# A change to a kernel

A Trainium2 kernel in raw Bass. Each change is traced through the code before it is run; then its result is given, and at the end why.

## The inputs

From the reference program:

~~~python
kernel_name = 'mk_gnn_ffn_d1_gnn_r8_cb85c2'
~~~

The reference program's inputs, by name, type and shape:

~~~text
x: float32 [384, 1024]
src: int32 [6144]
dst: int32 [6144]
edge_type_5: int32 [6144]
L0_gnn_edge_type_weights: float32 [4]
L0_gnn_wq: float32 [1024, 1024]
L0_gnn_bq: float32 [1024]
L0_gnn_wk: float32 [1024, 1024]
L0_gnn_bk: float32 [1024]
L0_gnn_wv: float32 [1024, 1024]
L0_gnn_bv: float32 [1024]
L0_gnn_wiq: float32 [1024, 1024]
L0_gnn_biq: float32 [1024]
L0_gnn_wik: float32 [1024, 1024]
L0_gnn_bik: float32 [1024]
L0_gnn_wiv: float32 [1024, 1024]
L0_gnn_biv: float32 [1024]
L0_gnn_wo: float32 [1024, 1024]
L0_gnn_bo: float32 [1024]
L0_ffn_q_w: float32 [1024, 1024]
L0_ffn_k_w: float32 [1024, 1024]
L0_ffn_v_w: float32 [64, 1024, 128]
L0_ffn_o_w: float32 [64, 128, 1024]
L0_ffn_sel_v_w: float32 [64, 1024]
L0_ffn_sel_o_w: float32 [64, 1024]
L0_ffn_route_scale: float32 [1]
~~~

## The kernel

This version passes the check below. Parts that the changes do not touch are left out, as marked.

~~~python
import concourse.bass as bass
from concourse import mybir
from contextlib import ExitStack
P = 128
N = 384
NT = N // P
D = 1024
KT = D // P
HALF = D // 2
EDGES = 6144
CHUNKS = EDGES // P
GD = 64
PAIRS = D // P
FH = 8
FE = 8
GROUPS = 2 * FH
EPS = 1e-5
GNN_SCALE = 1.0 / 8.0
FFN_SCALE = float(P) ** -0.5
# ... lines 20 to 27 stand in the diff
LANE = 32
DIRECT = SLOTS
# ... lines 30 to 35 stand in the diff
    yield "v", 0, 1
    for h in range(FH):
        yield "q", h
        yield "k", h
# ... lines 40 to 57 left out
PLACE = {name: U_HEAD + 1 + n for n, name in enumerate(laid_out())}
UNITS = U_HEAD + 1 + len(PLACE)
R = {name: U_HEAD + n for n, name in enumerate(ring_order())}
PLACE["router",] = U_HEAD
U_ROUTER = R["router",]
assert U_HEAD % RING == 2 and U_ROUTER == U_HEAD + 1
# ... lines 64 to 69 stand in the diff
LB = 5
VF = ((2, 3, 4), (0, 1, 2))
SF = TF = (5, 6, 7)
YF = ((3, 4), (5, 6))
# ... lines 74 to 76 left out
PIECE = CHUNKS // PAIRS
# ... lines 78 to 96 left out
class Tally:
    def __init__(self, sem):
        self.sem, self.n, self.turns = sem, 0, 0
# ... lines 100 to 102 left out
    def value(self):
        return self.turns + self.n
    def enter(self, turn, per_turn):
        self.start, self.per_turn = self.n, per_turn
        self.turns = turn * per_turn
    def leave(self, turns):
        assert self.n - self.start == self.per_turn, (self.n - self.start, self.per_turn)
        self.n, self.turns = self.start + self.per_turn * turns, 0
def gnn_switch_kernel(nc, x_in, units, biases, bo, edge_type_weights, route_scale, edge_cols, src_row, dst_row, out):
# ... lines 112 to 115 left out
    with ctx:
        def sb(name, shape, dt):
            return ctx.enter_context(nc.sbuf_tensor(name, shape, dt))
        def sem(name):
            return ctx.enter_context(nc.semaphore(name))
        w_raw = sb("w_raw", [P, RING, D], fp32)
        w_hi = sb("w_hi", [P, RING, D], f32r)
        w_lo = sb("w_lo", [P, RING, D], f32r)
        hT_hi, hT_lo = sb("hT_hi", [P, KT, N], f32r), sb("hT_lo", [P, KT, N], f32r)
        large_at = (nc.sbuf_base + 31) // 32 * 32
        large = sb("large", [P, 6 * KT * N], f32r)
        late = nc.alloc_sbuf_tensor_at("late", [P, 6 * KT * N], fp32, offset=large_at)
        qT_hi, qT_lo, kT_hi, kT_lo, vT_hi, vT_lo = (
            large[:, a * KT * N:(a + 1) * KT * N].rearrange("p (k n) -> p k n", k=KT) for a in range(6))
        oT_hi, oT_lo = hT_hi, hT_lo
        o_raw = late[:, 0:FE * D].rearrange("p (e n) -> p e n", e=FE)
        copied = late[:, FE * D:(FE + COPY_BUFS) * D].rearrange("p (b n) -> p b n", b=COPY_BUFS)
        q2_hi, q2_lo = sb("q2_hi", [P, N], f32r), sb("q2_lo", [P, N], f32r)
        k2_hi, k2_lo = sb("k2_hi", [P, N], f32r), sb("k2_lo", [P, N], f32r)
        v2_hi, v2_lo = sb("v2_hi", [P, NT, P], f32r), sb("v2_lo", [P, NT, P], f32r)
        pT_hi, pT_lo = sb("pT_hi", [P, NT, N], f32r), sb("pT_lo", [P, NT, N], f32r)
# ... lines 137 to 142 stand in the diff
        spare = mask8[:, 1:3, :].rearrange("p t n -> p (t n)")
        hot_row = spare[:, 0:384].bitcast(bf16).rearrange("p (c n) -> p c n", c=6)
        hot_tile = spare[:, 384:432].bitcast(bf16).rearrange("p (c n) -> p c n", c=6)
        in_tile = spare[:, 464:512].rearrange("p (c n) -> p c n", c=6)
        chosen = spare[:, 544:640].bitcast(bf16).rearrange("p (t g) -> p t g", t=NT)
        scratch = sb("scratch", [P, 6144], fp32)
        normed = scratch[:, 3072:6144].rearrange("p (t d) -> p t d", t=NT)
        rows = scratch[:, 0:2 * PIECE * P].bitcast(int32).rearrange("p (a n) -> p a n", a=2)
        same = scratch[:, 3072:3072 + PIECE * (PIECE + 1) * P // 4].bitcast(bf16)
# ... lines 152 to 160 stand in the diff
        gated = scratch[:, 4224:4992].rearrange("p (b n) -> p b n", b=2)
        context = scratch[:, 4992:4992 + N]
        v_sum = scratch[:, 5376:5376 + N].rearrange("p (t d) -> p t d", t=NT)
        y_rows = [scratch[:, a * D:(a + 1) * D] for a in range(4)]
        slots = scratch[:, 0:SLOTS * P].rearrange("p (a d) -> p a d", a=SLOTS)
        best = scratch[:, 5760:6048].rearrange("p (a g) -> p a g", a=6)
        tile_of = scratch[:, 6048:6096]
        place_of = scratch[:, 6096:6144]
# ... lines 169 to 171 left out
        bias = sb("bias", [P, 6, KT], fp32)
        edge = sb("edge", [P, 3, CHUNKS], int32)
        key = sb("key", [P, CHUNKS], fp32)
        dup = scratch[:, 4416:4416 + CHUNKS]
# ... lines 176 to 179 left out
        weight = scratch[:, 4480:4480 + CHUNKS]
# ... lines 181 to 210 left out
        bank = [psum(f"bank{i}", 512) for i in range(3)]
# ... lines 212 to 220 left out
        hi_ready, unit_used = sem("hi_ready"), sem("unit_used")
# ... lines 222 to 230 left out
        qkv_hi_done, qkv_lo_done = sem("qkv_hi_done"), sem("qkv_lo_done")
        rows_landed, keys_made = sem("rows_landed"), sem("keys_made")
        diagonal_ready, no_edge_landed = sem("diagonal_ready"), sem("no_edge_landed")
        picks_made, cells_ready = sem("picks_made"), sem("cells_ready")
        edge_landed, edges_landed, mask_landed = sem("edge_landed"), sem("edges_landed"), sem("mask_landed")
        etw_abs_ready, etw_exp, etw_log = sem("etw_abs_ready"), sem("etw_exp"), sem("etw_log")
# ... lines 237 to 243 stand in the diff
        pair_out = sem("pair_out")
        oT_hi_done, oT_lo_done, bo_added = sem("oT_hi_done"), sem("oT_lo_done"), sem("bo_added")
        router_exp, router_back, gates_ready = sem("router_exp"), sem("router_back"), sem("gates_ready")
# ... lines 247 to 267 left out
        def out_part(table, n):
            return table[:, n // 2 * 2:n // 2 * 2 + 2, n % 2 * HALF:(n % 2 + 1) * HALF]
        def stage(i):
            if i < 3:
                return y_rows[(3, 1, 2)[i]]
            return x[:, i - 3, :] if i < 6 else y_more[:, i - 6, :]
        def turned(g):
            return bank[(7, 6)[g]][:]
        def by_halves(tile, banks_of):
            return tile.rearrange("p (b g n) -> p b g n", g=2, n=GD)[:, 0:BLOCKS, banks_of, :]
        def from_bank(b):
            return bank[b][:].rearrange("p (b n) -> p b n", n=GD)
# ... lines 280 to 288 left out
        def _(sp):
# ... lines 290 to 293 left out
            for f in range(2):
                cols = slice(f * HALF, (f + 1) * HALF)
# ... lines 296 to 305 left out
            for t, others in enumerate((slice(1, 3), slice(0, 3, 2), slice(0, 2))):
                sp.dma_start(mask_blocks[:, t, others, :],
                             no_edge.unsqueeze(1).to_broadcast([P, 2, P])).then_inc(no_edge_landed, 16)
            for s in range(RING):
                sp.wait_ge(lo_ready[s], 1)
                sp.dma_start(w_raw[:, s, :], units[RING + s]).then_inc(raw_landed[s], 16)
# ... lines 312 to 322 stand in the diff
            sp.wait_ge(zeros_ready, 1)
            sp.dma_start(sums_dram[N:2 * N, :].rearrange("(p r) d -> p (r d)", p=P).rearrange("p (c d) -> p c d", d=P),
# ... lines 325 to 331 stand in the diff
            def load_unit(*name):
                r = R[name]
                sp.wait_ge(lo_ready[r % RING], r // RING)
# ... lines 335 to 345 left out
            for u in range(U_HEAD // RING * RING, U_HEAD):
# ... lines 347 to 377 left out
            def load_sums(n):
# ... lines 379 to 381 left out
                dst = x[:, n, :] if n < NT else y_rows[n - NT]
                sp.dma_start(dst, sums_dram[n * P:(n + 1) * P, :]).then_inc(sums_landed[n % NT], 16)
# ... lines 384 to 390 left out
            for f in range(2):
                for t in range(NT):
                    sp.wait_ge(out_added, 2 * NT + NT * f + t + 1)
                    sp.dma_start(out_tiles[:, t, f * HALF:(f + 1) * HALF],
                                 x[:, t, f * HALF:(f + 1) * HALF]).then_inc(out_stored, 16)
            sp.wait_ge(out_stored, 16 * 2 * NT)
        @block.gpsimd
        def _(pool):
# ... lines 399 to 412 left out
            def make_lo(u, s):
                pool.wait_ge(hi_ready, u + 1)
                pool.tensor_tensor(w_lo[:, s, :], w_raw[:, s, :], w_hi[:, s, :].bitcast(fp32),
                                   ALU.subtract).then_inc(lo_ready[s], 1)
            def scatter(cells, values, landed):
                pool.indirect_dma_start(out=mask_dram, out_offset=bass.IndirectOffsetOnAxis(ap=cells, axis=0),
                                        in_=values, in_offset=None, bounds_check=N * N - 1,
# ... lines 420 to 432 left out
            make_lo(0, 0)
            pool.wait_ge(picks_made, 4)
            make_lo(2, 2)
            make_lo(3, 0)
# ... lines 437 to 442 left out
            for j in range(PAIRS):
                pool.wait_ge(cells_ready, j + 1)
                if j > 0:
                    pool.wait_ge(edges_landed, 16 * PIECE * j)
# ... lines 447 to 454 stand in the diff
            pool.iota(row_i[:], pattern=[[1, 1]], base=0, channel_multiplier=1).then_inc(ffn_consts, 1)
            for c in range(6):
                pool.memset(block_of[:, c:c + 1], float(c - 8)).then_inc(ffn_consts, 1)
# ... lines 458 to 464 stand in the diff
            rstds_of(1, 0, NT)
            pool.wait_ge(lo_ready[1], R["v", 0, 1] // RING + 1)
            make_lo(U_ROUTER + 1, 0)
            def lo_of(*name):
# ... lines 469 to 471 left out
                pool.tensor_tensor(w_lo[:, s, :], w_raw[:, s, :], w_hi[:, s, :].bitcast(fp32),
                                   ALU.subtract).then_inc(lo_ready[s], 1)
            def scatter_rows(h, k, t):
# ... lines 475 to 482 left out
                pool.indirect_dma_start(out=slots_dram, out_offset=bass.IndirectOffsetOnAxis(ap=slot_of[:, c:c + 1], axis=0),
                                        in_=gated_rows[:, k, t, :], in_offset=None, bounds_check=SLOT_TILES - 1,
                                        oob_is_err=False).then_inc(gated_rows_landed, 16)
            def add_rows(h, i):
# ... lines 487 to 497 left out
                pool.indirect_dma_start(out=sums_dram, out_offset=bass.IndirectOffsetOnAxis(ap=row_of[:, h, i:i + 1], axis=0),
# ... lines 499 to 531 left out
        def _(act):
# ... lines 533 to 536 left out
            for dst, src in ((etw[:], edge_type_weights.partition_broadcast(P)), (bias[:], biases),
                             (rs[:], route_scale.partition_broadcast(P))):
                act.dma_start(dst, src).then_inc(consts_landed, 16)
            def hi_at(base, step, per):
                first, turn = base
                u = first + step
                s = u % RING
                landed = 16 * (u // RING + 1)
                act.wait_ge(raw_landed[s], turn * (16 * per // RING) + landed)
                act.wait_ge(unit_used, turn * per + (u - (RING - 1)))
                act.activation(w_hi[:, s, :], w_raw[:, s, :], ACT.Copy).then_inc(hi_ready, 1)
            def hi_fixed(u, fresh=False):
                s = u % RING
                act.wait_ge(raw_landed[s], 16 * (u // RING + 1))
                if not fresh:
                    act.wait_ge(unit_used, u - (RING - 1))
                act.activation(w_hi[:, s, :], w_raw[:, s, :], ACT.Copy).then_inc(hi_ready, 1)
            def normalise(turn, t):
                act.wait_ge(shift_ready, turn * NT + t + 1)
                act.activation(normed[:, t, :], x[:, t, :], ACT.Identity, scale=rstd[:, t:t + 1],
                               bias=shift[:, t:t + 1]).then_inc(normed_ready, 1)
            def first_hT_hi(t, f):
                act.wait_ge(normed_T, 2 * t + f + 1)
                act.activation(whole_to(hT_hi, t, f), whole_from(t, f), ACT.Copy).then_inc(hT_hi_done, 1)
            def hT_his(t):
                for f in range(2):
                    n = 2 * t + f
                    act.wait_ge(normed_T, LN_STEPS + n + 1)
                    act.activation(hT_hi[:, :, t * P + f * GD:t * P + (f + 1) * GD], from_bank(LN_BANKS[n]),
                                   ACT.Copy).then_inc(hT_hi_done, 1)
# ... lines 567 to 572 left out
            hi_fixed(0, fresh=True)
# ... lines 574 to 576 left out
            hi_fixed(1, fresh=True)
# ... lines 578 to 582 left out
            act.activation(etw_abs[:], w8[:], ACT.Ln, bias=1.0).then_inc(etw_log, 1)
            hi_fixed(2, fresh=True)
            with act.Fori(0, PAIRS) as j:
                act.wait_ge(keys_made, j + 1)
                load_rows(j + 1)
                for i, dst in enumerate((qT_hi, kT_hi, vT_hi)):
                    act.wait_ge(unit_used, j * 3 + i + 1)
# ... lines 590 to 610 stand in the diff
            def exp_of(pair, head):
                act.wait_ge(max_ready, pair * 2 + head + 1)
                for t in range(NT):
# ... lines 614 to 650 stand in the diff
            hT_his(0)
            hi_fixed(U_HEAD)
            normalise(1, 1)
            hi_fixed(R["v", 0, 1])
            hT_his(1)
            hi_fixed(U_ROUTER)
            normalise(1, 2)
            hT_his(2)
            hi_fixed(R["q", 0])
            act.wait_ge(unit_used, U_ROUTER + 1)
            act.activation(route[:, 0].rearrange("p g e -> p (g e)"), bank[RF][:, 0:N], ACT.Exp,
                           scale=-1.0).then_inc(router_exp, 1)
            hi_fixed(R["k", 0])
            def f_hi_of(dst, b, done, need):
                act.wait_ge(unit_used, need)
                act.activation(dst[:], bank[b][:, 0:N], ACT.Copy).then_inc(done, 1)
            def f_exp_of(head):
                if head > 1:
                    act.wait_ge(y_landed[0], landed(head - 1))
                for t in range(NT):
                    act.wait_ge(f_max, head * NT + t + 1)
                    act.activation(F[:, t, :], bank[SF[t]][:, 0:N], ACT.Exp, bias=neg_mx[:, t:t + 1],
                                   scale=FFN_SCALE, accum_out=row_sum[:, t:t + 1]).then_inc(f_exp, 1)
            def fv_hi_of(head):
                act.wait_ge(v_gated, head * 6 + 6)
                act.activation(v2_hi[:], v_sum, ACT.Copy).then_inc(fv_hi_done, 1)
            def f_pT_hi_of(head, banks=TF):
                for g in range(2):
                    act.wait_ge(f_probs_T, head * NT + g + 1)
                    act.activation(by_halves(pT_hi[:].rearrange("p m n -> p (m n)"), g), from_bank(banks[g]),
                                   ACT.Copy).then_inc(f_pT_hi, 1)
                act.wait_ge(f_probs_T, head * NT + NT)
                act.activation(pT_hi[:, NT - 1, N - P:N], bank[banks[2]][:, 0:P], ACT.Copy).then_inc(f_pT_hi, 1)
            def context_of(head):
                act.wait_ge(f_context, head + 1)
                act.activation(context, bank[context_bank(head)][:, 0:N], ACT.Copy).then_inc(context_ready, 1)
            def hi_ring(*name):
# ... lines 688 to 690 left out
                act.wait_ge(unit_used, r - (RING - 1))
                act.activation(w_hi[:, s, :], w_raw[:, s, :], ACT.Copy).then_inc(hi_ready, 1)
# ... lines 693 to 700 left out
            def copy_out(h, m):
# ... lines 702 to 707 left out
                act.activation(copied[:, m % COPY_BUFS, :], late[:, bass.ds(copy_value[m // 2], D)],
                               ACT.Copy).then_inc(copied_act, 1)
# ... lines 710 to 713 left out
            def gcT_of(h):
                act.wait_ge(slots_T, 2 * h + 1)
                act.activation(by_halves(gcT[:].rearrange("p a n -> p (a n)"), 0),
                               turned(0).rearrange("p (b n) -> p b n", n=GD), ACT.Copy).then_inc(gcT_act, 1)
            def y_out(h, i, f):
# ... lines 719 to 725 left out
                act.activation(stage(i)[:, f * HALF:(f + 1) * HALF], bank[YF[i % 2][f]][:],
                               ACT.Copy).then_inc(y_act, 1)
            def gc_hi_of(e):
                act.wait_ge(gated_T, e + 1)
                act.activation(hT_hi[:, e, :], bank[1 + e % 2][:, 0:N], ACT.Copy).then_inc(gc_hi_done, 1)
# ... lines 731 to 788 left out
        def _(dve):
# ... lines 790 to 836 left out
            def make_lo(turn, s):
                dve.wait_ge(hi_ready, turn * RING + (s + 1))
                dve.tensor_tensor(w_lo[:, s, :], w_raw[:, s, :], w_hi[:, s, :].bitcast(fp32),
                                  ALU.subtract).then_inc(lo_ready[s], 1)
            make_lo(0, 1)
            def qkv_lo_of(j, i, dst, hi):
                dve.wait_ge(qkv_hi_done, j * 3 + i + 1)
                dve.scalar_tensor_tensor(dst[:, j, :], bank[i][:, 0:N], bias[:, i, bass.ds(j, 1)],
                                         hi[:, j, :].bitcast(fp32), ALU.add, ALU.subtract).then_inc(qkv_lo_done, 1)
# ... lines 846 to 849 left out
            def repeats(j, first, end):
                dve.wait_ge(keys_made, j + 1)
                for c in range(first, end):
                    at, wide = j * PIECE + c, (PIECE - c) * P
# ... lines 854 to 887 left out
            make_lo(1, 1)
            qkv_lo_of(0, 2, vT_lo, vT_hi)
            with dve.Fori(1, PAIRS) as j:
                step.enter(j - 1, PIECE)
                key_row(j)
                make_lo(j, 2)
                add_bo(j)
                repeats(j, 0, 2)
                qkv_lo_of(j, 0, qT_lo, qT_hi)
                repeats(j, 2, PIECE)
                cells_of(j)
                qkv_lo_of(j, 1, kT_lo, kT_hi)
                make_lo(j + 1, 1)
                qkv_lo_of(j, 2, vT_lo, vT_hi)
            step.leave(PAIRS - 1)
            make_lo(PAIRS, 2)
            def split_lo(dst, src, hi, b, done):
                if b is None:
                    dve.tensor_tensor(dst, src, hi.bitcast(fp32), ALU.subtract).then_inc(done, 1)
                else:
                    dve.scalar_tensor_tensor(dst, src, b, hi.bitcast(fp32), ALU.add, ALU.subtract).then_inc(done, 1)
            def max_of(pair, head):
                for t in range(NT):
                    c = NT * head + t
                    dve.wait_ge(scores_done, pair * 6 + 2 * t + head + 1)
# ... lines 913 to 920 left out
            def norm_of(pair, head):
                cs = slice(NT * head, NT * head + NT)
                dve.wait_ge(exp_done, pair * 6 + NT * head + NT)
                step.add(dve.reciprocal(inv_sum[:, cs], row_sum[:, cs]))
                settled()
# ... lines 926 to 963 stand in the diff
            dve.wait_ge(unit_used, U_WO + 4)
            for t in range(NT):
                add_gnn(0, t)
            dve.wait_ge(out_added, NT)
            for t in range(NT):
                layer_stats(t, 0)
            make_lo((U_WO + 7) // RING, 1)
            for t in range(NT):
                if t < NT - 1:
                    dve.wait_ge(tile_done, t + 1)
                else:
                    dve.wait_ge(unit_used, U_WO + 8)
# ... lines 976 to 979 left out
                if t == 1:
                    hT_los(0)
                    make_lo(U_HEAD // RING, U_HEAD % RING)
            for t in range(1, NT):
                hT_los(t)
                if t == 1:
                    dve.wait_ge(hi_ready, U_ROUTER + 1)
                    dve.tensor_tensor(w_lo[:, 1, :], w_raw[:, 1, :], w_hi[:, 1, :].bitcast(fp32),
# ... lines 988 to 1153 left out
            def gate_values(head, g, need):
                dve.wait_ge(unit_used, need)
# ... lines 1156 to 1208 left out
            def copy_out(h, m):
# ... lines 1210 to 1215 left out
                dve.tensor_copy(copied[:, m % COPY_BUFS, :], late[:, bass.ds(copy_value[m // 2], D)]).then_inc(copied_dve, 1)
# ... lines 1217 to 1242 left out
            def gcT_of(h):
                dve.wait_ge(slots_T, 2 * h + 2)
                dve.tensor_copy(by_halves(gcT[:].rearrange("p a n -> p (a n)"), 1),
                                turned(1).rearrange("p (b n) -> p b n", n=GD)).then_inc(gcT_dve, 1)
            def y_out(h, i):
# ... lines 1248 to 1252 left out
                dve.tensor_copy(stage(i)[:, HALF:D], bank[YF[i % 2][1]][:]).then_inc(y_dve, 1)
# ... lines 1254 to 1262 left out
            def add_out_tile(f, t, banks):
                dve.tensor_tensor(x[:, t, f * HALF:(f + 1) * HALF], bank[banks[t]][:, 0:HALF],
                                  x[:, t, f * HALF:(f + 1) * HALF], ALU.add).then_inc(out_added, 1)
            def add_out(f, need, banks):
                dve.wait_ge(unit_used, need)
# ... lines 1268 to 1336 left out
            def gc_lo_of(e):
                dve.wait_ge(gc_hi_done, e + 1)
                split_lo(hT_lo[:, e, :], bank[1 + e % 2][:, 0:N], hT_hi[:, e, :], None, gc_lo_done)
# ... lines 1340 to 1358 left out
            for t in range(NT):
                if t < NT - 1:
                    dve.wait_ge(tile_done, NT - 1 + t + 1)
                else:
                    dve.wait_ge(unit_used, R["d", 7] + 1)
                add_out_tile(1, t, OF_LAST[1])
        @block.tensor
        def _(pe):
            def three(dst, a_hi, a_lo, b_hi, b_lo, first, last):
                pe.matmul(dst, a_hi, b_hi, start=first, stop=False)
                pe.matmul(dst, a_hi, b_lo, start=False, stop=False)
                return pe.matmul(dst, a_lo, b_hi, start=False, stop=last)
# ... lines 1371 to 1383 stand in the diff
                    c = slice(kk * HALF, (kk + 1) * HALF)
                    if kk and second_half:
                        pe.wait_ge(*second_half)
                    for t in range(NT):
                        tok = slice(t * P, (t + 1) * P)
                        k = 2 * i + kk
                        if third and t == 2 and k == 0:
                            pe.wait_ge(*third)
                        last = three(bank[banks[t]][:, 0:HALF], a_hi[:, k, tok], a_lo[:, k, tok], w_hi[:, s, c],
                                     w_lo[:, s, c], k == 0, k == KT - 1)
                last.then_inc(unit_used, 1)
            def closing_row_unit(u, banks, a_hi, a_lo):
                s = unit_ready(0, u)
                for t in range(NT):
                    tok = slice(t * P, (t + 1) * P)
                    for kk in range(2):
                        c = slice(kk * HALF, (kk + 1) * HALF)
                        k = 6 + kk
                        last = three(bank[banks[t]][:, 0:HALF], a_hi[:, k, tok], a_lo[:, k, tok], w_hi[:, s, c],
                                     w_lo[:, s, c], False, k == KT - 1)
                    last.then_inc(unit_used if t == NT - 1 else tile_done, 1)
            def turn(dst, src):
                return pe.transpose(dst, src, ident[:])
            def turn_by_halves(banks, blocks, done):
                for i, block in enumerate(blocks):
                    for g in range(2):
                        rows = slice(g * GD, (g + 1) * GD)
                        last = pe.transpose(banks[g][:, i * GD:(i + 1) * GD], block[rows, :], ident[rows, rows])
                        if i == len(blocks) - 1:
# ... lines 1413 to 1416 left out
            def first_normed_turns(t):
# ... lines 1418 to 1421 left out
                for f in range(2):
                    for k in range(4):
                        last = turn(bank[FIRST_BANKS[2 * t + f]][:, k * P:(k + 1) * P],
                                    normed[:, t, (4 * f + k) * P:(4 * f + k + 1) * P])
                    last.then_inc(normed_T, 1)
            def normed_turns(t):
                pe.wait_ge(normed_ready, 1 + t + 1)
                turn_by_halves((bank[LN_BANKS[2 * t]], bank[LN_BANKS[2 * t + 1]]),
                               [normed[:, t, k * P:(k + 1) * P] for k in range(KT)], normed_T)
# ... lines 1431 to 1439 left out
            for k in range(KT):
                pe.matmul(bank[0][:, 0:N], w_hi[:, 0, k * P:(k + 1) * P], hT_hi[:, k, :], start=k == 0, stop=False)
            unit_ready(0, 0)
            for k in range(KT):
                pe.matmul(bank[0][:, 0:N], w_lo[:, 0, k * P:(k + 1) * P], hT_hi[:, k, :], start=False, stop=False)
            pe.wait_ge(hT_lo_done, LN_STEPS)
            for k in range(KT):
                last = pe.matmul(bank[0][:, 0:N], w_hi[:, 0, k * P:(k + 1) * P], hT_lo[:, k, :], start=False,
                                 stop=k == KT - 1)
            last.then_inc(unit_used, 1)
            for i in range(1, 3):
                column_unit(0, i, bank[i], hT_hi, hT_lo)
            with pe.Fori(1, PAIRS) as j:
# ... lines 1453 to 1462 stand in the diff
                            p = slice(GD * head, GD * head + GD)
                            last = pe.matmul(bank[NT * head + t][:, 0:N], a[p, tok], b[p, :], start=n == 0,
                                             stop=n == 2)
                            if n == 2:
                                last.then_inc(scores_done, 1)
            def probs_block(head, n):
                return S[:, NT * head + n % NT, n // NT * P:(n // NT + 1) * P]
            def last_probs_of(pair, head, group):
                pe.wait_ge(norm_done, pair * 6 + NT * head + NT)
                turn(bank[NT * group + 2][:, 0:P], probs_block(head, BLOCKS)).then_inc(probs_T, 1)
# ... lines 1473 to 1519 stand in the diff
            pe.wait_ge(max_ready, PAIRS * 2)
# ... lines 1521 to 1527 stand in the diff
            first_probs_of(1, 0)
            project(2)
            attend(PAIRS - 1)
            project(3, (oT_lo_done, PAIRS))
            project(4)
            for t in range(NT):
                tok = slice(t * P, (t + 1) * P)
                if t == NT - 1:
                    normed_turns(0)
                for k in range(2, KT):
                    u = U_WO + 4 + k // 2
                    s = unit_ready(0, u) if t == 0 and k % 2 == 0 else u % RING
                    c = slice(k % 2 * HALF, (k % 2 + 1) * HALF)
                    last = three(bank[WO_BANKS[1][t]][:, 0:HALF], oT_hi[:, k, tok], oT_lo[:, k, tok], w_hi[:, s, c],
                                 w_lo[:, s, c], False, k == KT - 1)
                    if t == NT - 1 and k % 2:
                        last.then_inc(unit_used, 1)
                if t < NT - 1:
                    last.then_inc(tile_done, 1)
            def first_values_of(i, t):
                r = R["v", 0, i]
                s = unit_ready(0, r)
                pe.wait_ge(hT_lo_done, LN_STEPS + 2 * t + 2)
                tok = slice(t * P, (t + 1) * P)
                for kk in range(2):
                    c = slice(kk * HALF, (kk + 1) * HALF)
                    k = 2 * i + kk
                    last = three(bank[VF[0][t]][:, 0:HALF], hT_hi[:, k, tok], hT_lo[:, k, tok], w_hi[:, s, c],
                                 w_lo[:, s, c], k == 0, False)
                if t == NT - 1:
                    last.then_inc(unit_used, 1)
# ... lines 1559 to 1566 left out
            column_unit(0, U_ROUTER, bank[RF], hT_hi, hT_lo)
# ... lines 1568 to 1576 left out
            def f_scores_of(head):
                pe.wait_ge(fq_lo_done, head + 1)
                pe.wait_ge(fk_lo_done, head + 1)
                for t in range(NT):
                    tok = slice(t * P, (t + 1) * P)
                    three(bank[SF[t]][:, 0:N], q2_hi[:, tok], q2_lo[:, tok], k2_hi[:], k2_lo[:], True,
                          True).then_inc(f_scores, 1)
            def f_probs_of(head, banks=TF):
                pe.wait_ge(f_norm, head * NT + NT)
                blocks = [F[:, n % NT, n // NT * P:(n // NT + 1) * P] for n in range(BLOCKS + 1)]
                turn_by_halves((bank[banks[0]], bank[banks[1]]), blocks[:BLOCKS], f_probs_T)
                turn(bank[banks[2]][:, 0:P], blocks[BLOCKS]).then_inc(f_probs_T, 1)
# ... lines 1589 to 1720 left out
            def dense_unit(n):
# ... lines 1722 to 1724 left out
                for kk in range(2):
                    k = 2 * i + kk
                    c = slice(kk * HALF, (kk + 1) * HALF)
                    if f == 0:
                        pe.wait_ge(gc_lo_done, k + 1)
                    for t in range(NT):
                        if n == 0 and kk == 0 and t == 1:
                            pe.wait_ge(y_act, act_rows(SLOTS * (FH - 1)))
                            pe.wait_ge(y_dve, dve_rows(SLOTS * (FH - 1)))
                        tok = slice(t * P, (t + 1) * P)
                        last = three(bank[OF_LAST[f][t]][:, 0:HALF], hT_hi[:, k, :][:, tok], hT_lo[:, k, :][:, tok],
                                     w_hi[:, s, c], w_lo[:, s, c], k == 0, k == KT - 1)
                    if kk:
                        last.then_inc(unit_used, 1)
# ... lines 1739 to 1743 left out
            s = unit_ready(0, R["d", 7])
            for t in range(NT):
                tok = slice(t * P, (t + 1) * P)
                for kk in range(2):
                    c = slice(kk * HALF, (kk + 1) * HALF)
                    last = three(bank[OF_LAST[1][t]][:, 0:HALF], hT_hi[:, 6 + kk, :][:, tok], hT_lo[:, 6 + kk, :][:, tok],
                                 w_hi[:, s, c], w_lo[:, s, c], False, kk == 1)
                last.then_inc(unit_used if t == NT - 1 else tile_done, 1)
def kernel(**inputs):
# ... lines 1753 to 1758 left out
    def column_units(w):
        o = w.shape[0] // P
        return w.reshape(o, P, KT, P).transpose(0, 3, 2, 1).reshape(o, P, D)
    def row_units(w):
        o = w.shape[1] // HALF
        return w.reshape(4, 2, P, o, HALF).transpose(3, 0, 2, 1, 4).reshape(o * 4, P, D)
    def by_turns(*lots):
        return np.stack(lots, axis=1).reshape(-1, P, D)
# ... lines 1767 to 1774 stand in the diff
    for h in range(FH):
        lots.append(row_units(v_w[h]))
        if h:
            lots.append(row_units(o_w[h - 1]))
        if h < FH - 1:
            lots += [q[h + 1:h + 2], k[h + 1:h + 2]]
    lots.append(row_units(o_w[FH - 1]))
    arrays = {
        "x": a["x"],
        "units": np.concatenate(lots),
        "biases": np.stack([g[n].reshape(KT, P).T for n in ("bq", "bk", "bv", "biq", "bik", "biv")], axis=1),
# ... lines 1786 to 1788 left out
        "edge_cols": np.stack([a[n].reshape(CHUNKS, P).T for n in ("src", "dst", "edge_type_5")], axis=1),
        "src_row": np.concatenate([a["src"], a["src"][:PIECE * P]]).reshape(PAIRS + 1, PIECE * P),
        "dst_row": np.concatenate([a["dst"], a["dst"][:PIECE * P]]).reshape(PAIRS + 1, PIECE * P),
# ... lines 1792 to 1801 left out
~~~

## The check

Each version is built for the chip and then run in the instruction-level simulator with its race detector on. The run must end, and the outputs must be finite and agree with the reference within bounds. A version can fail by a data race, a semaphore race, a deadlock, NaN or inf, wrong values, a read of memory that it has not written, or a refusal by the build. The simulator fills memory that was never written with NaN and refuses most reads of bytes that still belong to an earlier tile.

## Change 1, to the kernel above

~~~diff
--- before.py
+++ after.py
@@ -20,8 +20,9 @@
 NO_EDGE = -(2.0 ** 120)
 RING = 3
 BLOCKS = NT * NT - 1
-U_PAIR = 3 * PAIRS
-U_WO = U_PAIR + 3 * PAIRS
+U_VAL = 3 * PAIRS
+U_WO = U_VAL + 3 * PAIRS
+BEFORE_TURNS = 5
 U_HEAD = U_WO + 8
 SLOTS = 8
 SLOT_TILES = SLOTS * P
@@ -30,6 +31,10 @@
 COPIES = 15
 COPY_BUFS = 10
 EXPERTS = 24
+def value_block(i):
+    return U_VAL + i + (2 if i == 7 else 0)
+def pair_unit(pair, which):
+    return U_VAL + (8 if pair else 7) + 2 * pair + which
 def ring_order():
     yield "v", 0, 0
     yield "router",
@@ -64,6 +69,7 @@
 FIRST_BANKS = (6, 7, 3, 4, 5, 2)
 LN_BANKS = (6, 7, 3, 4, 5, 0)
 WO_BANKS = ((3, 4, 5), (0, 1, 2))
+VALUE_BANKS = ((5, 6, 7), (0, 1, 2))
 LN_STEPS = 2 * NT
 RF = 1
 RB = 6
@@ -137,6 +143,8 @@
         gcT = sb("gcT", [P, 2, HALF], fp32)
         y_more = sb("y_more", [P, 2, D], fp32)
         x = sb("x", [P, NT, D], fp32)
+        values = (y_more[:].rearrange("p a d -> p (a d)")[:, 0:NT * HALF].rearrange("p (t d) -> p t d", t=NT),
+                  late[:, 4 * KT * N:4 * KT * N + NT * HALF].rearrange("p (t d) -> p t d", t=NT))
         mask8 = sb("mask8", [P, NT, N], fp32)
         no_edge = mask8[:].rearrange("p t n -> p (t n)")[:, D:D + P]
         gates = mask8[:, 0, :].rearrange("p (t g) -> p t g", t=NT)
@@ -152,9 +160,7 @@
         later = scratch[:, 2304:2304 + PIECE * P]
         picked = scratch[:, 5424:5424 + 4 * CHUNKS].rearrange("p (k c) -> p k c", k=4)
         S = scratch[:, 0:6 * N].rearrange("p (t n) -> p t n", t=6)
-        v2T = scratch[:, 5760:5760 + N]
         pT = scratch[:, 3072:5376].rearrange("p (a m n) -> p a m n", a=2, m=NT)
-        v2 = scratch[:, 5376:5760].rearrange("p (t d) -> p t d", t=NT)
         route = scratch[:, 0:3072].rearrange("p (a g e) -> p a g e", a=8, e=FE)
         F = scratch[:, 3072:3072 + NT * N].rearrange("p (t n) -> p t n", t=NT)
         gated_rows = scratch[:, 4224:4992].rearrange("p (k t d) -> p k t d", k=2, t=NT)
@@ -237,7 +243,7 @@
         dve_step = sem("dve_step")
         q2_hi_done, q2_lo_done, k2_hi_done, k2_lo_done = (sem("q2_hi_done"), sem("q2_lo_done"), sem("k2_hi_done"),
                                                           sem("k2_lo_done"))
-        v2T_ready, v2_back, v2_done = sem("v2T_ready"), sem("v2_back"), sem("v2_done")
+        value_tile, values_done = sem("value_tile"), sem("values_done")
         scores_done, max_ready, exp_done, norm_done = (sem("scores_done"), sem("max_ready"), sem("exp_done"),
                                                        sem("norm_done"))
         probs_T, pT_done = sem("probs_T"), sem("pT_done")
@@ -312,11 +318,11 @@
             sp.wait_ge(diagonal_ready, 1)
             for t in range(NT):
                 sp.dma_start(mask_blocks[:, t, t, :], diagonal[:]).then_inc(no_edge_landed, 16)
-            with sp.Fori(2, U_PAIR // RING) as turn:
+            with sp.Fori(2, U_VAL // RING) as turn:
                 for s in range(RING):
                     sp.wait_ge(lo_ready[s], turn)
                     sp.dma_start(w_raw[:, s, :], units[turn * RING + s]).then_inc(raw_landed[s], 16)
-            with sp.Fori(U_PAIR // RING, U_PAIR // RING + 4) as turn:
+            with sp.Fori(U_VAL // RING, U_VAL // RING + 4) as turn:
                 for s in range(RING):
                     sp.wait_ge(lo_ready[s], turn)
                     sp.dma_start(w_raw[:, s, :], units[turn * RING + s]).then_inc(raw_landed[s], 16)
@@ -325,7 +331,7 @@
                          zeros[:].unsqueeze(1).to_broadcast([P, 3 * KT, P])).then_inc(zeros_landed, 16)
             sp.dma_start(slots_dram.rearrange("(a p) d -> p a d", p=P),
                          zeros[:].unsqueeze(1).to_broadcast([P, SLOTS, P])).then_inc(zeros_landed, 16)
-            with sp.Fori(U_PAIR // RING + 4, U_HEAD // RING) as turn:
+            with sp.Fori(U_VAL // RING + 4, U_HEAD // RING) as turn:
                 for s in range(RING):
                     sp.wait_ge(lo_ready[s], turn)
                     sp.dma_start(w_raw[:, s, :], units[turn * RING + s]).then_inc(raw_landed[s], 16)
@@ -447,8 +453,8 @@
                 for c in range(j * PIECE, (j + 1) * PIECE):
                     scatter(cell[:, c:c + 1], weight[:, c:c + 1], edges_landed)
                 make_lo(3 * j + 6, 0)
-            make_lo(U_PAIR + 4, 1)
-            make_lo(U_PAIR + 5, 2)
+            make_lo(U_VAL + 4, 1)
+            make_lo(U_VAL + 5, 2)
             pool.memset(ahead, 1.0).then_inc(pool_step, 1)
             pool.memset(ones, 1.0).then_inc(ffn_consts, 1)
             pool.iota(count_i[:], pattern=[[1, P]], base=0, channel_multiplier=0).then_inc(ffn_consts, 1)
@@ -458,7 +464,7 @@
             pool.wait_ge(pool_step, 6)
             pool.affine_select(out=ahead, in_=ahead, compare_op=ALU.is_gt, fill=0.0, base=0,
                                pattern=[[1, P]], channel_multiplier=-1).then_inc(ffn_consts, 1)
-            with pool.Fori(U_PAIR // RING + 2, U_HEAD // RING) as turn:
+            with pool.Fori(U_VAL // RING + 2, U_HEAD // RING) as turn:
                 for s in range(RING):
                     make_lo(turn * RING + s, s)
             make_lo(U_WO + 6, 0)
@@ -590,21 +596,18 @@
                     act.activation(dst[:, j, :], bank[i][:, 0:N], ACT.Identity,
                                    bias=bias[:, i, bass.ds(j, 1)]).then_inc(qkv_hi_done, 1)
                     hi_at((0, j), i + 3, 3)
-            def q2_hi_of(turn, b):
-                act.wait_ge(unit_used, U_PAIR + 1 + turn * 3)
-                act.activation(q2_hi[:], bank[6][:, 0:N], ACT.Identity, bias=b).then_inc(q2_hi_done, 1)
-            def k2_hi_of(turn, b, at=6):
-                act.wait_ge(unit_used, U_PAIR + 2 + turn * 3)
-                act.activation(k2_hi[:], bank[at][:, 0:N], ACT.Identity, bias=b).then_inc(k2_hi_done, 1)
-            def v2_of(pair):
-                act.wait_ge(v2_back, pair + 1)
-                act.activation(v2, bank[7][:, 0:N].rearrange("p (t d) -> p t d", t=NT), ACT.Copy).then_inc(v2_done, 1)
+            def q2_hi_of(pair):
+                act.wait_ge(unit_used, pair_unit(pair, 0) + 1)
+                act.activation(q2_hi[:], bank[6][:, 0:N], ACT.Identity, bias=bias[:, 3, pair:pair + 1]).then_inc(q2_hi_done, 1)
+            def k2_hi_of(pair):
+                act.wait_ge(unit_used, pair_unit(pair, 1) + 1)
+                act.activation(k2_hi[:], bank[7][:, 0:N], ACT.Identity, bias=bias[:, 4, pair:pair + 1]).then_inc(k2_hi_done, 1)
             def pT_of(pair, head, group=None):
                 banks = NT * (head if group is None else group)
                 alone = group is not None
                 act.wait_ge(probs_T, pair * 6 + (NT * head + 1 if alone else head + 1))
                 act.activation(pT[:, head, NT - 1, N - P:N], bank[banks + 2][:, 0:P], ACT.Copy).then_inc(pT_done, 1)
-                for g in range(2):
+                for g in range(2 if alone or head == 0 else 1):
                     act.wait_ge(probs_T, pair * 6 + (NT * head + 2 if alone else 2 * head + 3) + g)
                     act.activation(by_halves(pT[:, head].rearrange("p m n -> p (m n)"), g), from_bank(banks + g),
                                    ACT.Copy).then_inc(pT_done, 1)
@@ -614,37 +617,39 @@
                     c = NT * head + t
                     act.activation(S[:, c, :], S[:, c, :], ACT.Exp, bias=neg_mx[:, c:c + 1],
                                    accum_out=row_sum[:, c:c + 1]).then_inc(exp_done, 1)
-            def oT_hi_of(pair, at):
+            def oT_hi_of(pair):
                 act.wait_ge(pair_out, pair + 1)
-                act.activation(oT_hi[:, at, :], bank[7][:, 0:N], ACT.Copy).then_inc(oT_hi_done, 1)
-            q2_hi_of(0, bias[:, 3, 0:1])
-            hi_fixed(U_PAIR + 3)
-            k2_hi_of(0, bias[:, 4, 0:1], 0)
-            hi_fixed(U_PAIR + 4)
+                act.activation(oT_hi[:, pair, :], bank[6][:, 0:N], ACT.Identity,
+                               bias=bias[:, 5, pair:pair + 1]).then_inc(oT_hi_done, 1)
+            hi_fixed(U_VAL + 3)
+            hi_fixed(U_VAL + 4)
             act.wait_ge(bo_added, PAIRS)
             act.wait_ge(edges_landed, 16 * CHUNKS)
             act.dma_start(mask8[:], mask_dram.rearrange("(t p n) k -> p t (n k)", t=NT, p=P)).then_inc(mask_landed, 16)
+            for u in range(U_VAL + 5, pair_unit(1, 0)):
+                hi_fixed(u)
+            q2_hi_of(0)
+            hi_fixed(pair_unit(1, 0))
+            k2_hi_of(0)
+            hi_fixed(pair_unit(1, 1))
             exp_of(0, 0)
             exp_of(0, 1)
-            with act.Fori(1, PAIRS) as j:
-                hi_at((U_PAIR, j), 2, 3)
-                q2_hi_of(j, bias[:, 3, bass.ds(j, 1)])
-                v2_of(j - 1)
+            for j in range(1, PAIRS):
+                q2_hi_of(j)
+                hi_fixed(pair_unit(j, 0) + 2)
+                hi_fixed(pair_unit(j, 1) + 2)
                 pT_of(j - 1, 0)
-                hi_at((U_PAIR, j), 3, 3)
                 pT_of(j - 1, 1)
-                k2_hi_of(j, bias[:, 4, bass.ds(j, 1)])
-                hi_at((U_PAIR, j), 4, 3)
-                oT_hi_of(j - 1, j - 1)
+                k2_hi_of(j)
+                oT_hi_of(j - 1)
                 exp_of(j, 0)
                 exp_of(j, 1)
             hi_fixed(U_WO + 2)
             pT_of(PAIRS - 1, 0, 0)
-            v2_of(PAIRS - 1)
             hi_fixed(U_WO + 3)
             pT_of(PAIRS - 1, 1, 0)
             hi_fixed(U_WO + 4)
-            oT_hi_of(PAIRS - 1, PAIRS - 1)
+            oT_hi_of(PAIRS - 1)
             for u in range(U_WO + 5, U_HEAD):
                 hi_fixed(u)
             normalise(1, 0)
@@ -926,38 +931,48 @@
                 for c in range(NT * head, NT * head + NT):
                     dve.tensor_scalar(S[:, c, :], S[:, c, :], inv_sum[:, c:c + 1], None,
                                       ALU.mult).then_inc(norm_done, 1)
-            def v2T_of(pair, b):
-                dve.wait_ge(unit_used, pair * 3 + (U_PAIR + 3))
-                dve.tensor_scalar(v2T, bank[7][:, 0:N], b, None, ALU.add).then_inc(v2T_ready, 1)
+            def values_of(g, t):
+                if t < NT - 1:
+                    dve.wait_ge(value_tile, (NT - 1) * g + t + 1)
+                else:
+                    dve.wait_ge(unit_used, value_block(4 * g + 3) + 1)
+                dve.tensor_copy(values[g][:, t, :], bank[VALUE_BANKS[g][t]][:, 0:HALF]).then_inc(values_done, 1)
+            def last_pT_of(pair):
+                dve.wait_ge(probs_T, pair * 6 + 6)
+                dve.tensor_copy(by_halves(pT[:, 1].rearrange("p m n -> p (m n)"), 1),
+                                from_bank(NT + 1)).then_inc(pT_done, 1)
             def q2_lo_of(pair, b):
                 dve.wait_ge(q2_hi_done, pair + 1)
                 split_lo(q2_lo[:], bank[6][:, 0:N], q2_hi[:], b, q2_lo_done)
-            def k2_lo_of(pair, b, at=6):
+            def k2_lo_of(pair, b):
                 dve.wait_ge(k2_hi_done, pair + 1)
-                split_lo(k2_lo[:], bank[at][:, 0:N], k2_hi[:], b, k2_lo_done)
-            def oT_lo_of(pair, at):
+                split_lo(k2_lo[:], bank[7][:, 0:N], k2_hi[:], b, k2_lo_done)
+            def oT_lo_of(pair, at, b):
                 dve.wait_ge(oT_hi_done, pair + 1)
-                split_lo(oT_lo[:, at, :], bank[7][:, 0:N], oT_hi[:, at, :], None, oT_lo_done)
+                split_lo(oT_lo[:, at, :], bank[6][:, 0:N], oT_hi[:, at, :], b, oT_lo_done)
             dve.wait_ge(rows_landed, 32 * (PAIRS + 1))
+            for t in range(NT):
+                values_of(0, t)
             q2_lo_of(0, bias[:, 3, 0:1])
-            k2_lo_of(0, bias[:, 4, 0:1], 0)
+            k2_lo_of(0, bias[:, 4, 0:1])
+            for t in range(NT):
+                values_of(1, t)
             max_of(0, 0)
             max_of(0, 1)
-            v2T_of(0, bias[:, 5, 0:1])
             norm_of(0, 0)
             norm_of(0, 1)
             with dve.Fori(1, PAIRS) as j:
                 step.enter(j - 1, 14)
                 q2_lo_of(j, bias[:, 3, bass.ds(j, 1)])
+                last_pT_of(j - 1)
                 k2_lo_of(j, bias[:, 4, bass.ds(j, 1)])
-                oT_lo_of(j - 1, j - 1)
+                oT_lo_of(j - 1, j - 1, bias[:, 5, bass.ds(j - 1, 1)])
                 max_of(j, 0)
                 max_of(j, 1)
                 norm_of(j, 0)
                 norm_of(j, 1)
-                v2T_of(j, bias[:, 5, bass.ds(j, 1)])
             step.leave(PAIRS - 1)
-            oT_lo_of(PAIRS - 1, PAIRS - 1)
+            oT_lo_of(PAIRS - 1, PAIRS - 1, bias[:, 5, PAIRS - 1:PAIRS])
             def add_gnn(f, t):
                 dve.tensor_tensor(x[:, t, f * HALF:(f + 1) * HALF], bank[WO_BANKS[f][t]][:, 0:HALF],
                                   x[:, t, f * HALF:(f + 1) * HALF], ALU.add).then_inc(out_added, 1)
@@ -1371,13 +1386,14 @@
             def unit_ready(turns, u):
                 pe.wait_ge(lo_ready[u % RING], turns + (u // RING + 1))
                 return u % RING
-            def column_unit(turns, u, dst, b_hi, b_lo):
-                s = unit_ready(turns, u)
-                for k in range(KT):
+            def column_unit(turns, u, dst, b_hi, b_lo, blocks=range(KT)):
+                s = unit_ready(turns, u) if blocks[0] == 0 else u % RING
+                for k in blocks:
                     c = slice(k * P, (k + 1) * P)
                     last = three(dst[:, 0:N], w_hi[:, s, c], w_lo[:, s, c], b_hi[:, k, :], b_lo[:, k, :], k == 0,
                                  k == KT - 1)
-                last.then_inc(unit_used, 1)
+                if blocks[-1] == KT - 1:
+                    last.then_inc(unit_used, 1)
             def row_unit(turns, u, banks, a_hi, a_lo, i, third=None, second_half=None):
                 s = unit_ready(turns, u)
                 for kk in range(2):
@@ -1453,10 +1469,12 @@
                 for i in range(3):
                     pe.wait_ge(qkv_lo_done, j * 3 + (i - 2))
                     column_unit(j, i, bank[i], hT_hi, hT_lo)
-            def scores_of(pair):
+            def scores_of(pair, emptied=None):
                 pe.wait_ge(q2_lo_done, pair + 1)
                 pe.wait_ge(k2_lo_done, pair + 1)
                 for t in range(NT):
+                    if emptied:
+                        pe.wait_ge(emptied, NT + t + 1)
                     tok = slice(t * P, (t + 1) * P)
                     for n, (a, b) in enumerate(((q2_hi, k2_hi), (q2_hi, k2_lo), (q2_lo, k2_hi))):
                         for head in range(2):
@@ -1473,47 +1491,52 @@
             def first_probs_of(head, group):
                 turn_by_halves((bank[NT * group], bank[NT * group + 1]), [probs_block(head, n) for n in range(BLOCKS)],
                                probs_T)
-            def values_back(pair):
-                pe.wait_ge(v2T_ready, pair + 1)
-                for t in range(NT):
-                    last = turn(bank[7][:, t * P:(t + 1) * P], v2T[:, t * P:(t + 1) * P])
-                last.then_inc(v2_back, 1)
             def attend(pair):
-                pe.wait_ge(v2_done, pair + 1)
+                pe.wait_ge(values_done, NT * (pair // 4 + 1))
                 pe.wait_ge(pT_done, pair * 6 + 6)
+                if pair:
+                    pe.wait_ge(oT_lo_done, pair)
+                pe.wait_ge(q2_lo_done, min(pair + 2, PAIRS))
                 for m in range(NT):
                     for head in range(2):
-                        p = slice(GD * head, GD * head + GD)
-                        last = pe.matmul(bank[7][p, 0:N], v2[:, m, p], pT[:, head, m, :], start=m == 0,
-                                         stop=m == NT - 1)
+                        d = pair % 4 * P + GD * head
+                        last = pe.matmul(bank[6][GD * head:GD * head + GD, 0:N], values[pair // 4][:, m, d:d + GD],
+                                         pT[:, head, m, :], start=m == 0, stop=m == NT - 1)
                 last.then_inc(pair_out, 1)
-            pe.wait_ge(qkv_lo_done, PAIRS * 3 - 2)
-            column_unit(0, U_PAIR, bank[6], qT_hi, qT_lo)
-            pe.wait_ge(qkv_lo_done, PAIRS * 3 - 1)
-            column_unit(0, U_PAIR + 1, bank[0], kT_hi, kT_lo)
-            pe.wait_ge(qkv_lo_done, PAIRS * 3)
-            s = unit_ready(0, U_PAIR + 2)
-            for k in range(KT):
-                c = slice(k * P, (k + 1) * P)
-                last = three(bank[7][:, 0:N], w_hi[:, s, c], w_lo[:, s, c], vT_hi[:, k, :], vT_lo[:, k, :], k == 0,
-                             k == KT - 1)
-                if k == 2:
-                    scores_of(0)
-            last.then_inc(unit_used, 1)
-            with pe.Fori(1, PAIRS) as j:
-                pe.wait_ge(k2_lo_done, j)
-                column_unit(j, U_PAIR, bank[6], qT_hi, qT_lo)
-                values_back(j - 1)
+            def value_rows(i):
+                u, banks = value_block(i), VALUE_BANKS[i // 4]
+                s = unit_ready(0, u)
+                for kk in range(2):
+                    c = slice(kk * HALF, (kk + 1) * HALF)
+                    k = i % 4 * 2 + kk
+                    if i < 4:
+                        pe.wait_ge(qkv_lo_done, 3 * k + 3)
+                    for t in range(NT):
+                        tok = slice(t * P, (t + 1) * P)
+                        last = three(bank[banks[t]][:, 0:HALF], vT_hi[:, k, tok], vT_lo[:, k, tok], w_hi[:, s, c],
+                                     w_lo[:, s, c], k == 0, k == KT - 1)
+                        if k == KT - 1 and t < NT - 1:
+                            last.then_inc(value_tile, 1)
+                last.then_inc(unit_used, 1)
+            for i in range(7):
+                value_rows(i)
+            pe.wait_ge(values_done, NT)
+            column_unit(0, pair_unit(0, 0), bank[6], qT_hi, qT_lo)
+            column_unit(0, pair_unit(0, 1), bank[7], kT_hi, kT_lo)
+            value_rows(7)
+            scores_of(0, values_done)
+            for j in range(1, PAIRS):
+                if j > 1:
+                    pe.wait_ge(oT_lo_done, j - 1)
+                column_unit(0, pair_unit(j, 0), bank[6], qT_hi, qT_lo)
+                column_unit(0, pair_unit(j, 1), bank[7], kT_hi, kT_lo, range(BEFORE_TURNS))
                 last_probs_of(j - 1, 0, 0)
                 last_probs_of(j - 1, 1, 1)
                 first_probs_of(0, 0)
                 first_probs_of(1, 1)
-                pe.wait_ge(q2_lo_done, j + 1)
-                column_unit(j, U_PAIR + 1, bank[6], kT_hi, kT_lo)
+                column_unit(0, pair_unit(j, 1), bank[7], kT_hi, kT_lo, range(BEFORE_TURNS, KT))
                 attend(j - 1)
                 scores_of(j)
-                pe.wait_ge(oT_lo_done, j)
-                column_unit(j, U_PAIR + 2, bank[7], vT_hi, vT_lo)
             def project(n, second_half=None):
                 row_unit(0, U_WO + n, WO_BANKS[n // 4], oT_hi, oT_lo, n % 4,
                          second_half=second_half)
@@ -1521,7 +1544,6 @@
             project(0)
             last_probs_of(PAIRS - 1, 0, 0)
             first_probs_of(0, 0)
-            values_back(PAIRS - 1)
             project(1)
             pe.wait_ge(pT_done, PAIRS * 6 - NT)
             last_probs_of(PAIRS - 1, 1, 0)
@@ -1767,8 +1789,10 @@
     q, k = column_units(f["q_w"]), column_units(f["k_w"])
     v_w = f["v_w"].reshape(FH, FE, D, P).transpose(0, 2, 1, 3).reshape(FH, D, FE * P)
     o_w = f["o_w"].reshape(FH, FE * P, D)
+    value_rows = row_units(g["wiv"].T)
+    pair_columns = by_turns(*(column_units(g[n]) for n in ("wiq", "wik")))
     lots = [by_turns(*(column_units(g[n]) for n in ("wq", "wk", "wv"))),
-            by_turns(*(column_units(g[n]) for n in ("wiq", "wik", "wiv"))),
+            value_rows[:7], pair_columns[:2], value_rows[7:], pair_columns[2:],
             row_units(g["wo"].T),
             column_units(np.concatenate([f["sel_v_w"], f["sel_o_w"]]))]
     lots += [q[:1], k[:1]]
~~~

### Trace

1. Hunks in order.
- Constants: `U_VAL` = 24, `U_WO` = 48, `BEFORE_TURNS` = 5.
- `value_block` and `pair_unit` are new unit indices. `VALUE_BANKS` is new.
- `values` is a pair of views, in `y_more` and in `late`. `v2` and `v2T` go.
- Semaphores `value_tile` and `values_done` replace the three v2 ones.
- SP and Pool loops: renamed bounds only.
- ACT: q2, k2 and oT helpers take banks 6, 7, 6. The second half of head 1's `pT` copy leaves ACT, and the loop is unrolled.
- DVE: `values_of`, `last_pT_of`, and a bias in `oT_lo_of`.
- PE: split `column_unit`, `scores_of(emptied)`, new `attend`, `value_rows`, reordered main loop; `values_back` goes.
- Host: new unit order.

2. Unit numbering. `value_block(0..6)` = 24..30 and `value_block(7)` = 33. `pair_unit(0,·)` = 31, 32; pair 1 gives 34, 35; pair 7 gives 46, 47. The host lists `value_rows[:7], pair_columns[:2], value_rows[7:], pair_columns[2:]`, the same order. `row_units` gives unit o*4+a holding input blocks 2a and 2a+1, matching `k = i % 4 * 2 + kk`. PE issues 24..30, 31, 32, 33, 34, 35 and so on, so `unit_used` stays in unit order.

3. Does each unit get a hi and a lo once? ACT's loop ends at 26 (`hi_at((0, j), i + 3, 3)`). Then come 27, 28, `range(29, 34)`, 34, 35, then 36/37 at j=1 up to 48/49 at j=7, then 50..55. Lo: Pool's `3*j+6` ends at 27, DVE makes 25 and 26, Pool makes 28, 29, then turns 10..17 (30..53), then 54, and DVE makes 55. No gap and no repeat.

4. Can the ring lock up? `hi_fixed(u)` needs `unit_used` ≥ u-2. hi 33 needs 31, meaning unit 30 is used; it precedes `q2_hi_of(0)`, which needs 32. hi 34 needs 32, `k2_hi_of(0)` needs 33. At j=1, hi 36 needs 34 and hi 37 needs 35, the latter already met by `q2_hi_of(1)`. At j=7, hi 49 needs 47. In the tail, hi 51 needs 49 (`project(0)`), and `project(0)` uses unit 48, converted in the loop. ACT's `edges_landed` wait sits after hi 28, and Pool's scatters need nothing later than hi 27. No cycle forms.

5. Value projection. `value_rows(0..3)` writes banks 5, 6, 7 while qkv readers use 0..2. For k, `qkv_lo_done` ≥ 3k+3 means `vT_lo[k]`, and through it `vT_hi[k]`, is written. i=3 waits for 24, so by i=4 banks 0..2 have been read. `value_tile` counts 1, 2 in group 0 and 3, 4 in group 1; DVE waits (2g+t+1), or `unit_used` 28 and 34 for the last tile. The counts match.

6. Does `values[1]` overwrite live `vT_hi`? It starts at 4*KT*N, exactly `vT_hi`, and covers 1536 words, k = 0..3. The first copy starts after tile 0 of k=7. PE may still read k=7, tokens 128..383, at words 2688..3071 of that region, which is disjoint. The Trainium skill's TensorE page states matmuls complete in program order, so k ≤ 6 is finished. The region is rewritten as `copied` only in the expert phase, much later; those waits are left out in part.

7. Is `values[0]` in `y_more` exclusive? It needs 1536 of 2048 words. The visible other use is `stage(i)` for i ≥ 6, in the expert phase. Early uses in left-out lines cannot be judged.

8. Banks at the start of pairs. `column_unit(31)` writes bank 6 after `values_done` ≥ 3, so banks 5..7 are copied out. `value_rows(7)` finishes banks 0..2. `scores_of(0, values_done)` waits 4, 5, 6 before writing banks t and 3+t: bank 0 holds value tile 0, which count 4 covers; t=2 also writes bank 5, emptied by count 1. PE writing bank 1 while DVE reads bank 0 is a different bank.

9. Loop banks, j=1. Bank 6 is rewritten after `scores_of(0)` waited `q2_lo_done` ≥ 1; bank 7 likewise on `k2_lo_done`. The split bank-7 group is interrupted only by transposes to banks 0..5, so its bits survive. `attend(0)` needs `q2_lo_done` ≥ 2, so bank 6's q2 has been read by DVE, and by ACT before that. At j=2 the column unit waits `oT_lo_done` ≥ 1; at j=7, 6. Heads occupy partitions 0..63 and 64..127, separate quadrants, so the two starts do not clear each other.

10. `pT_done` now has two incrementing engines. Per pair 0..6, ACT gives 3+2 and DVE 1, totalling 6; `attend` waits for all 6p+6, and the next pair's transposes come after that attend, so no other increment can substitute. For pair 7, ACT's `alone` calls give 3+3. The wait for 48-3 = 45 is 42 plus ACT's head-0 copies. DVE waits `probs_T` 6p+6 and reads bank 4; ACT reads bank 3. Overwriting `pT` follows the previous attend through PE order.

11. Cross-engine order in loop j: ACT runs q2_hi, pT, k2_hi, oT_hi, exp; DVE runs q2_lo, last_pT, k2_lo, oT_lo, max, norm; PE runs q, part of k, turns, rest of k, attend, scores. Each wait names something earlier on another engine: the turns need norm(j-1), attend needs pT and q2_lo(j), scores need k2_lo(j). Rewriting `q2_hi` waits for unit pair_unit(j,0), issued after the previous scores.

12. Do `project` calls lose the removed `oT_lo_done` ≥ j? After the loop PE has seen 6. `project(0..2)` reads k ≤ 5. `project(3)` reads k=6 after `attend(7)` waited 7, and k=7 waits 8. `normed_turns(0)` reuses banks 6 and 7 later still. Covered.

13. Numbers. Adding `biv` after attention equals adding it to the values, since the normalised probabilities sum to one. `bias[:, 5, pair]` is indexed by feature in the pair, matching partition 64*head+d. hi is bank plus bias rounded, lo is bank plus bias minus hi. The `values` columns use d = pair%4*128 + 64*head. The removed v2 steps did not feed `step`, so 14 remains plausible from the same norm and max calls.

14. Operands: fp32 SBUF values against fp32 `pT`, as the former v2; DVE copies take one PSUM input. SBUF does not grow.

15. Forecast: no failure is met. The riskiest access is `values_of(1, 0)` writing over `vT_hi` while PE still reads it, closed by `value_tile` ≥ 3 together with the disjoint words of k=7. What remains uncertain is unprinted use of `y_more`.

Verdict before the run: it passes the check (chance of passing: 87 in 100).

### Result

The version passed the check.

## Why change 1 passed

A near version failed with a data race:

~~~text
PsumBankConflict: PSUM bank conflict (core 0): PE WRITE(bank6) and the earlier DVE READ(bank6) both use PSUM bank 6, partitions 0-31, and nothing orders them: the earlier instruction is DVE instruction #147 and engine PE is only synchronized with DVE instructions through #145.
Prior Instruction I-3078 : DVE TensorCopy wait:S[value_tile]>=2 out=[dt.float32@y_more_set+512:[[2048, 128], [1, 512]]] in=[dt.float32@bank6_set:[[512, 128], [1, 512]]]  update:S[values_done]++1
[cut]
~~~

From that version to this one:

~~~diff
--- before.py
+++ after.py
@@ -1521,4 +1521,5 @@
             for i in range(7):
                 value_rows(i)
+            pe.wait_ge(values_done, NT)
             column_unit(0, pair_unit(0, 0), bank[6], qT_hi, qT_lo)
             column_unit(0, pair_unit(0, 1), bank[7], kT_hi, kT_lo)
~~~

The place where the near version breaks is the hand-over of bank 6 from the value projection to pair 0's q columns. `VALUE_BANKS[0]` is (5, 6, 7), so tile 1 of the first value half accumulates in bank 6. DVE empties it in `values_of(0, 1)`, after `value_tile` reaches 2. PE then issues `column_unit(0, pair_unit(0, 0), bank[6], qT_hi, qT_lo)` into the same bank, and `column_unit(0, pair_unit(0, 1), bank[7], kT_hi, kT_lo)` into the bank of tile 2. `pe.wait_ge(values_done, NT)` stands before both, so three copies have completed first.

The near version differs by that line alone. Its message names DVE TensorCopy #147, `wait:S[value_tile]>=2`, from bank 6 to `y_more` at +512: this is `values_of(0, 1)`. PE was ordered only through DVE #145, likely `make_lo(PAIRS, 2)`: it follows the last `qkv_lo_done` increment and raises `lo_ready[2]` to 9, which PE waits for at unit 26. The later waits of `scores_of(0, values_done)` come after both column units, too late.

The rule comes from the message, and the Trainium skill's PSUM page agrees: two engines on one bank and quadrant must be ordered. On the chip that page gives a `PSUM_COLLISION` error and wrong data when the two accesses coincide, and a value tile could also be overwritten before it is copied (not run).

The trace in hindsight. Step 8 decided it: it names `values_done` ≥ 3 ahead of the write to bank 6, exactly the line the near version lacks. Step 15 ranks another access as riskiest, the copy over `vT_hi`; its ordering by `value_tile` ≥ 3 holds.

Step 6 is false in one range: "tokens 128..383, at words 2688..3071". Those words are all of k = 7; tokens 128..383 are words 2816..3071. The copy covers words 0..1535, so the conclusion stands.

The other counts recompute: units 31..35, hi waits, 45 for `pT_done`. Steps 6, 7 and 13 leaned on left-out lines for `late`, `y_more` and the count of 14; the assert in `Tally.leave` checks that count as the kernel is traced, and the pass settles the other two for the simulator only.

To carry over. When a PSUM bank passes from one accumulation to another inside a reordered PE stream, check that PE has a wait that covers the copy that empties it before the first new matmul. A wait placed before a later user of other banks does not cover it.
